# A change to a kernel

A Trainium2 kernel in raw Bass. Each change is traced through the code before it is run; then its result is given, and at the end why.

## The inputs

The reference program's inputs, by name, type and shape:

~~~text
L0_attn_x: float32 [2, 1024, 512]
L0_attn_Wq: float32 [512, 512]
L0_attn_bq: float32 [512]
L0_attn_Wk: float32 [128, 512]
L0_attn_bk: float32 [128]
L0_attn_Wv: float32 [128, 512]
L0_attn_bv: float32 [128]
L0_attn_Wo: float32 [512, 512]
L0_attn_bo: float32 [512]
L0_ffn_gate_w: float32 [1408, 512]
L0_ffn_up_w: float32 [1408, 512]
L0_ffn_down_w: float32 [512, 1408]
L0_ffn_gate_s: float32 [1408]
L0_ffn_up_s: float32 [1408]
L0_ffn_down_s: float32 [512]
~~~

## The kernel

This version passes the check below. Parts that the changes do not touch are left out, as marked.

~~~python
import itertools
from contextlib import ExitStack
import numpy as np
import concourse.bass as bass
import concourse.mybir as mybir
F32 = mybir.dt.float32
F32R = mybir.dt.float32r
BF16 = mybir.dt.bfloat16
ALU = mybir.AluOpType
ACT = mybir.ActivationFunctionType
AX = mybir.AxisListType
B, T, D = 2, 1024, 512
NKV, HD, F = 8, 16, 1408
KT = D // 128
FI = F // 128
NG = B * NKV
LEAD = 4
NP_ = 8
QPART = (0, 1, 0)
KPART = (0, 0, 1)
NC_ = 16 * len(KPART)
class Count:
    def __init__(self, sem):
        self.sem, self.v = sem, 0
    def add(self, n=1):
        self.v += n
        return (self, self.v)
    def now(self):
        return (self, self.v)
class Queue:
    def __init__(self):
        self.items, self.seen = [], {}
        self.exact, self.full = None, None
    def wait(self, *points):
        for c, v in points:
            if v > self.seen.get(c, 0):
                self.seen[c] = v
                self.items.append(lambda e, c=c, v=v: e.wait_ge(c.sem, v))
    def do(self, fn, c=None, n=1):
        if c is None:
            self.items.append(fn)
            return None
        self.items.append(lambda e: fn(e).then_inc(c.sem, n))
        return c.add(n)
    def run(self, e, flag):
        for f in self.items:
            f(e)
        low_bits = e.value_load(flag)
        with e.If(low_bits > 0):
            for f in self.full:
                f(e)
        with e.Else():
            for f in self.exact:
                f(e)
def post_ln_layer(nc, xT_d, x_d, wqk_d, wv_d, bqk_d, bv_d, wo_d, bo_d, wf_d, gs_d, us_d, ds_d,
                  cos_d, sin_d, id_d, sw_d, out_d):
    mscr = nc.dram_tensor("mscr", [2, 2, 4, 512], F32, kind="Internal").ap()
    pscr = nc.dram_tensor("pscr", [2 * 5, 2, 128, 1024], F32, kind="Internal").ap()
    vscr = nc.dram_tensor("vscr", [8, 256, 1024], F32, kind="Internal").ap()
    rscr = nc.dram_tensor("rscr", [8, 8, 1024], F32, kind="Internal").ap()
    with ExitStack() as ctx:
        def sb(name, shape, dt=F32):
            return ctx.enter_context(nc.sbuf_tensor(name, shape, dt))
        counts = []
        def count(name):
            counts.append(Count(ctx.enter_context(nc.semaphore(name))))
            return counts[-1]
        wo = sb("wo", [128, KT, 512])
        x1a = sb("x1a", [128, 8, 512])
        x1b = sb("x1b", [128, 8, 512])
        ds = sb("ds", [128, 512])
        bv = sb("bv", [128, 128])
        bqk = sb("bqk", [128, 5])
        gs = sb("gs", [128, FI])
        us = sb("us", [128, FI])
        ident = sb("ident", [128, 128])
        half = sb("half", [128, 8])
        st = sb("st", [128, 4, 6])
        mv = sb("mv", [128, 4, 2])
        ve = sb("ve", [128, 2, 4])
        nmx = sb("nmx", [128, 2, 16])
        msp = sb("msp", [128, 32], F32R)
        mrow = sb("mrow", [128, 2, 32])
        dn = sb("dn", [128, 64])
        rn = sb("rn", [128, 64])
        lowb = sb("lowb", [128, 1])
        ones = sb("ones", [128, 1])
        flag = sb("flag", [1, 1], mybir.dt.int32)
        base_a = nc.sbuf_base
        A = sb("A", [128, 17152])
        wqk = A[:, 0:2560].rearrange("p (m k c) -> p m k c", m=5, k=KT)
        wv = A[:, 2560:3072].rearrange("p (k c) -> p k c", k=KT)
        xT = A[:, 3072:7168].rearrange("p (h k t) -> p h k t", h=2, k=KT)
        cosT = A[:, 7168:8192]
        sinT = A[:, 8192:9216]
        qraw = [A[:, 9216 + 1024 * i:10240 + 1024 * i] for i in range(2)]
        qrots = [A[:, 11264 + 1024 * i:12288 + 1024 * i] for i in range(2)]
        bo = A[:, 13312:13824]
        swap = A[:, 13824:13952]
        wf = A[:, 0:16896].rearrange("p (i j c) -> p i j c", i=FI, j=3)
        NB_ = 9216 + 512 * NP_ + 2208 + 1024 + 6144 + 1024
        base = nc.sbuf_base
        Bn = sb("Bn", [128, NB_])
        def at(name, off, shape, dt=F32):
            return nc.alloc_sbuf_tensor_at(name, shape, dt, offset=base + off)
        o = 0
        Qt, Kt = [], []
        for i in range(3):
            Qt.append(at(f"Qt{i}", 4 * o, [128, 2, 1024], F32R))
            Kt.append(at(f"Kt{i}", 4 * o + 8192, [128, 1024], F32R))
            o += 3072
        Pb = [Bn[:, o + 512 * i:o + 512 * i + 512] for i in range(NP_)]
# ... lines 113 to 119 left out
        AT = [Bn[:, o + 1024 * i:o + 1024 * i + 1024] for i in range(6)]
        o += 6144
        RB = Bn[:, o:o + 1024]
        o += 1024
        assert o == NB_
        PSA = ctx.enter_context(nc.psum_tensor("PSA", [128, 4, 512], F32))
        PS2 = ctx.enter_context(nc.psum_tensor("PS2", [128, 3, 512], F32))
        PV = ctx.enter_context(nc.psum_tensor("PV", [128, 512], F32))
        sp, pe, act, dve, pool = (Queue() for _ in range(5))
        def load(dst, src, name, q=sp):
            c = count(name)
            return q.do(lambda e: e.dma_start(dst, src), c, 16)
        r_wqk = [None] * 5
        r_xT = [[None, None], [None, None]]
        r_xT[0][0] = load(xT[:, 0], xT_d[0, 0], "l_xT0")
        r_wqk[4] = load(wqk[:, 4], wqk_d[:, 4], "l_wk", act)
        r_xT[0][1] = load(xT[:, 1], xT_d[0, 1], "l_xT1")
        r_bqk = load(bqk[:, :], bqk_d, "l_bqk", act)
        r_wqk[0] = load(wqk[:, 0], wqk_d[:, 0], "l_wq0")
        r_swap = load(swap, sw_d, "l_swap", act)
        r_sin = load(sinT, sin_d, "l_sin")
        r_cos = load(cosT, cos_d, "l_cos")
        r_wv = load(wv, wv_d, "l_wv")
        r_bv = load(bv[:, :], bv_d, "l_bv")
        for m in (1, 2, 3):
            r_wqk[m] = load(wqk[:, m], wqk_d[:, m], f"l_wq{m}")
        r_id = load(ident[:, :], id_d, "l_id2")
        r_late = {}
        def load_late(*names):
            where = {"wo": (wo[:, :, :], wo_d), "bo": (bo, bo_d), "ds": (ds[:, :], ds_d), "gs": (gs[:, :], gs_d),
                     "us": (us[:, :], us_d)}
            for nm in names:
                r_late[nm] = load(*where[nm], f"l_{nm}")
        def load_x(b, part):
            t = slice(2 * part, 2 * part + 2)
            r_late[f"x{b}{part}"] = load(x1[b][:, t, :], x_d[b][:, t, :], f"l_x{b}{part}")
# ... lines 156 to 166 left out
        def add_bo(b):
            pool.wait(r_late["bo"])
            for t in range(8):
                pool.wait(r_late[f"x{b}{t // 2}"])
                v = pool.do(lambda e, t=t: e.tensor_tensor(x1[b][:, t, :], x1[b][:, t, :], bo, ALU.add), c_xb)
            r_xb.append(v)
        c_fill = count("c_fill")
        c_rel = [count("c_rel0"), count("c_rel1")]
        ring = [1]
        def slot():
            s = 1 - ring[0]
            ring[0] = s
            pe.wait(c_rel[s].now())
            return s, PSA[:, 2 * s:2 * s + 2, :]
        c_ev = count("c_ev")
        c_rot = [count(f"c_rot{i}") for i in range(2)]
        c_rp = count("c_rp")
        c_hm = count("c_hm")
# ... lines 185 to 187 left out
        qn = [0]
        free_raw = [(), ()]
        c_parts = [count(f"c_parts{i}") for i in range(2)]
        r_parts = {}
        last_xT = {}
        r_idle = []
        def product(ps, b, m, h, k, c):
            pe.wait(r_wqk[m], r_xT[b][h])
            last_xT[b] = pe.do(lambda e: e.matmul(ps, wqk[:, m, k, :], xT[:, h, k, :], start=(k == 0), stop=(k == KT - 1)),
                               c)
            return last_xT[b]
        def project(b, m, idle=False):
            s, ps = (None, PS2[:, 0:2, :]) if idle else slot()
            if idle:
                pe.wait(r_idle[-1])
            for h in range(2):
                for k in range(KT):
                    r = product(ps[:, h, :], b, m, h, k, c_fill if (h, k) == (1, KT - 1) else None)
                    if idle and (h, k) != (1, KT - 1):
                        yield
            i = qn[0] % 2
            qn[0] += 1
            raw, qrot = qraw[i], qrots[i]
            act.wait(r, r_bqk, *free_raw[i])
            r_ev = act.do(lambda e: e.activation(raw.rearrange("p (a t) -> p a t", a=2), ps, ACT.Identity,
                                                 bias=bqk[:, m:m + 1]), c_ev if idle else c_rel[s])
            if idle:
                r_idle.append(r_ev)
            sp.wait(r_ev)
            sp.do(lambda e: e.dma_start(qrot[0:64, :], raw[64:128, :]), c_rot[i], 16)
            r_rot = sp.do(lambda e: e.dma_start(qrot[64:128, :], raw[0:64, :]), c_rot[i], 16)
            pool.wait(r_ev, r_rot, r_cos, r_sin)
            pool.do(lambda e: e.tensor_tensor(raw, raw, cosT, ALU.mult), c_rpp)
            r = pool.do(lambda e: e.tensor_tensor(qrot, qrot, sinT, ALU.mult), c_rpp)
            pool.wait(r)
            r = pool.do(lambda e: e.tensor_tensor(raw, raw, qrot, ALU.add), c_rpp)
            yield
            act.wait(r)
            r = act.do(lambda e: e.copy(qrot.bitcast(F32R), raw), c_hm)
            pool.wait(r)
            r = pool.do(lambda e: e.tensor_tensor(raw, raw, qrot, ALU.subtract), c_rpp)
            yield
            sp.wait(r)
            write_parts(b, m, i)
        def write_parts(b, m, i):
            for a, part in enumerate((qrots[i], qraw[i])):
                r_parts[b, m] = sp.do(lambda e, a=a, part=part: e.dma_start(pscr[5 * b + m, a], part), c_parts[i], 16)
            free_raw[i] = (r_parts[b, m],)
        c_swp = count("c_swp")
        c_cs = count("c_cs")
        c_lo = count("c_lo")
        def turn_pairs(i, h, bank, r_ev):
            cols = slice(512 * h, 512 * h + 512)
            raw, qrot, cos, sin = (x[:, cols] for x in (qraw[i], qrots[i], cosT, sinT))
            pe.wait(r_ev, r_swap)
            r_sw = pe.do(lambda e: e.matmul(bank, swap, raw, start=True, stop=True), c_swp)
            pool.wait(r_ev, r_sw, r_cos)
            r_c = pool.do(lambda e: e.tensor_tensor(raw, raw, cos, ALU.mult), c_cs)
            dve.wait(r_sw, r_sin)
            r_free = dve.do(lambda e: e.tensor_tensor(qrot, bank, sin, ALU.mult), c_rp)
            dve.wait(r_free, r_c)
            r = dve.do(lambda e: e.tensor_tensor(raw, raw, qrot, ALU.add), c_rp)
            act.wait(r)
            r_hi = act.do(lambda e: e.copy(qrot.bitcast(F32R), raw), c_hm)
            dve.wait(r_hi)
            r_lo = dve.do(lambda e: e.tensor_tensor(raw, raw, qrot, ALU.subtract), c_lo)
            return r_hi, r_lo, r_free
        def values(b, idle=False):
            s, ps = (None, PS2[:, 0:2, :]) if idle else slot()
            if idle:
                pe.wait(r_idle[-1])
            pe.wait(r_wv)
            for t in range(8):
                pe.wait(r_xT[b][t // 4])
                for k in range(KT):
                    last = t == 7 and k == KT - 1
                    r = pe.do(lambda e, t=t, k=k: e.matmul(
                        ps[:, t // 4, 128 * (t % 4):128 * (t % 4) + 128],
                        xT[:, t // 4, k, 128 * (t % 4):128 * (t % 4) + 128], wv[:, k, :],
                        start=(k == 0), stop=(k == KT - 1)), c_fill if last else None)
                if idle and t < 7:
                    yield
            last_xT[b] = r
            dve.wait(r, r_bv, r_cst)
            for h in range(2):
                v = dve.do(lambda e, h=h: e.tensor_tensor(
                    Vp[:, b, 4 * h:4 * h + 4, :, 0:HD],
                    ps[:, h, :].rearrange("p (t v c) -> p t v c", t=4, v=NKV),
                    bv[:, :].rearrange("p (o v c) -> p o v c", o=1, v=NKV).to_broadcast([128, 4, NKV, HD]),
                    ALU.add), c_v if idle or h == 0 else c_rel[s])
            r_vp[b] = v
            if idle:
                r_idle.append(v)
            yield
        r_vp = {}
        c_mr = [count(f"c_mr{i}") for i in range(3)]
        r_s2last = {}
        r_rep = {}
        def gather(n):
            b, kv = divmod(n, NKV)
            i = n % 3
            if n >= 3:
                sp.wait(r_s2last[n - 3])
            sp.wait(r_parts[b, 4])
            h0 = 4 * (kv % 2)
            ks = pscr[5 * b + 4].rearrange("a (r h) t -> a r h t", h=8)[:, :, kv, :]
            qs = pscr[5 * b + kv // 2].rearrange("a (r h) t -> a r h t", h=8)
            for p in (0, 64):
                for j in range(3):
                    sp.do(lambda e, p=p, j=j: e.dma_start(
                        Kt[i][p + 16 * j:p + 16 * j + 16, :].bitcast(F32), ks[KPART[j]]), c_rep[i], 16)
            sp.wait(r_parts[b, kv // 2])
            for p in (0, 64):
                h = h0 + p // 32
                for j in range(3):
                    v = sp.do(lambda e, p=p, h=h, j=j: e.dma_start(
                        Qt[i][p + 16 * j:p + 16 * j + 16, :, :].bitcast(F32), qs[QPART[j], :, h:h + 2, :]),
                        c_rep[i], 16)
            r_rep[n, 0] = r_rep[n, 1] = v
        c_rep0 = [count(f"c_rep0{h}") for h in range(2)]
        def gather_k0(r_hi, r_lo):
            for q, part, j, r in ((sp, 0, 0, r_hi), (act, 0, 1, r_hi), (sp, 1, 2, r_lo)):
                q.wait(r)
                src = (qrots, qraw)[part][0][0:128:8, :]
                for p in (0, 64):
                    free = q.do(lambda e, p=p, j=j, src=src: e.dma_start(
                        Kt[0][p + 16 * j:p + 16 * j + 16, :].bitcast(F32), src), c_rep0[0], 16)
            return free
        def gather_q0(qh, r_hi, r_lo):
            cols = slice(512 * qh, 512 * qh + 512)
            for part, j, r in ((0, 0, r_hi), (0, 2, r_hi), (1, 1, r_lo)):
                for g in range(4):
                    q = act if qh == 0 and g >= 2 else sp
                    q.wait(r)
                    p = 64 * (g // 2) + 16 * j
                    v = q.do(lambda e, p=p, g=g, part=part: e.dma_start(
                        Qt[0][p:p + 16, g % 2, cols].bitcast(F32), (qrots, qraw)[part][1][g:128:8, cols]),
                        c_rep0[qh], 16)
            r_rep[0, qh] = v
        c_mx = count("c_mx")
        c_ms = count("c_ms")
        c_md = [count(f"c_md{i}") for i in range(2)]
        r_mr = {}
        def maxima(n, g, qt):
            i = n % 3
            s, ps = slot()
            pe.wait(r_rep[n, qt // 4])
            for h in range(2):
                p = 64 * (g // 2)
                r = pe.do(lambda e, h=h, p=p: e.matmul(
                    ps[:, h, :], Qt[i][p:p + NC_, g % 2, 128 * qt:128 * qt + 128],
                    Kt[i][p:p + NC_, 512 * h:512 * h + 512], start=True, stop=True),
                          c_fill if h == 1 else None)
                if h == 0:
                    yield
            dve.wait(r)
            hh = 2 * n + qt // 4
            if hh >= 2:
                dve.wait(r_msp[hh - 2])
            c0 = 4 * g + qt % 4
            r_mxs[hh, s] = dve.do(lambda e: e.tensor_reduce(nmx[:, hh % 2, c0:c0 + 1], ps, AX.XY, ALU.max,
                                                            negate=True), c_rel[s])
        r_mxs = {}
        r_msp = {}
        def turn_max(hh):
# ... lines 353 to 366 left out
            if hh >= 2:
                sp.wait(r_mr[hh - 2])
            out = mscr[hh % 2].rearrange("a g (t b c) -> b (a g t) c", t=4, b=4)
            r_mw[hh] = sp.do(lambda e: e.dma_start(out, mrow[:, hh % 2, :]), c_md[hh % 2], 16)
# ... lines 371 to 394 left out
        r_den = {}
        def scores(n, qh, kt, g):
            i = n % 3
            c = s2n[0]
            s2n[0] += 1
            pe.wait(r_exp[c - 3] if c >= 3 else r_idle[-1])
            pe.wait(r_mr[2 * n + qh], r_rep[n, qh])
            rows = slice(64 * (g // 2), 64 * (g // 2) + NC_ + 2)
            r = pe.do(lambda e: e.matmul(PS2[:, c % 3, :], Kt[i][rows, 128 * kt:128 * kt + 128],
                                         Qt[i][rows, g % 2, 512 * qh:512 * qh + 512], start=True, stop=True), c_s2)
            r_s2last[n] = r
            act.wait(r)
            if c >= NP_:
                act.wait(r_pv[(c - NP_) // 4])
            r_exp[c] = act.do(lambda e: e.activation(Pb[c % NP_], PS2[:, c % 3, :], ACT.Exp, scale=0.25), c_exp)
        def weigh(u):
            n, w = divmod(u, 16)
            qh, kt = divmod(w, 8)
            b, kv = divmod(n, NKV)
            if kt == 0:
                pe.wait(r_vp[b])
                if u >= 8:
                    pe.wait(r_pve[2 * n + qh - 1])
            for g in range(4):
                c = 4 * u + g
# ... lines 420 to 426 left out
            if kt == 7:
                finish(n, qh, r)
        def finish(n, qh, r):
            b, kv = divmod(n, NKV)
            h = 2 * n + qh
# ... lines 432 to 443 left out
        def regroup(kc):
            sp.wait(*r_num[4 * kc + 2], *r_num[4 * kc + 3])
            if kc >= 1:
                sp.wait(r_recip[kc - 1])
            src = vscr[kc].rearrange("(h r) t -> h r t", r=32)
            r = sp.do(lambda e: e.dma_start(dn[:, :], src[:, 16, :].rearrange("h (a c) -> h a c", c=64)), c_dr, 16)
            dve_later.append((kc, r))
            if kc >= 6:
                sp.wait(r_pj[0])
            r_nr[kc] = sp.do(lambda e: e.dma_start(AT[kc % 6], src[:, 0:16, :]), c_nr[kc % 2], 16)
# ... lines 454 to 480 left out
        r_x1 = {}
        def normalise(dst, src, r_src, done, then):
            n = len(src)
            dve.wait(*r_src, *last_ln)
# ... lines 485 to 518 left out
        def whole(*gens):
            for g in gens:
                for _ in g:
                    pass
        def spread(gen, n, w, gaps):
            blocks.setdefault((n, w), []).append(gen)
            u = 16 * n + w
            for gap in gaps:
                u += gap
                background.setdefault(divmod(u, 16), []).append(lambda: next(gen, None))
        blocks = {}
        cur = [0]
        background = {}
        def put(n, w, f):
            background.setdefault((n, w), []).append(f)
        pe.wait(r_v1)
        for _ in range(3):
            pe.do(lambda e: e.matmul(PV[:, :], Vflat[:, 0:128], Vflat[:, 0:512], start=True, stop=True))
        banks = [slot()[1], slot()[1]]
        def fill(i, h, ks=range(KT)):
            m = (4, 0)[i]
            for k in ks:
                r = product(banks[i][:, h, :], 0, m, h, k, c_fill if k == KT - 1 else None)
            if ks[-1] < KT - 1:
                return None
            act.wait(r, r_bqk)
            return act.do(lambda e: e.activation(qraw[i][:, 512 * h:512 * h + 512], banks[i][:, h, :], ACT.Identity,
                                                 bias=bqk[:, m:m + 1]), c_ev if h == 0 else c_rel[i])
        qn[0] = 2
        r_k = [fill(0, 0), fill(0, 1)]
        r_part = [turn_pairs(0, h, PS2[:, h, :], r_k[h]) for h in range(2)]
        r_q = [fill(1, 0)]
        fill(1, 1, range(1))
        gather_k0(*r_part[1][0:2])
        r_part.append(turn_pairs(1, 0, PS2[:, 2, :], r_q[0]))
        gather_q0(0, *r_part[2][0:2])
        r_q.append(fill(1, 1, range(1, KT)))
        r_part.append(turn_pairs(1, 1, PV[:, :], r_q[1]))
        r_idle.append(r_part[3][2])
        vals, second = values(0, True), project(0, 1, True)
        next(vals)
        gather_q0(1, *r_part[3][0:2])
        for i, m in enumerate((4, 0)):
            sp.wait(r_part[2 * i + 1][1])
            write_parts(0, m, i)
            free_raw[i] += (c_rep0[0].now(), c_rep0[1].now())
        gather(1)
        stream = [(n, qt, g) for n in range(NG) for qh in range(2) for qt in range(4 * qh, 4 * qh + 4)
                  for g in (2, 0, 3, 1)]
        def steps():
            for k, (n, qt, g) in enumerate(stream):
                yield from maxima(n, g, qt)
                if k % 16 == 15:
                    turn_max(k // 16)
                yield
        halves = steps()
        def advance(k):
            for _ in range(k):
                next(halves, None)
        fine = itertools.chain(vals, second)
        for k in range(8):
            advance(4)
            next(fine, None)
        for k in range(LEAD):
            advance(4)
            next(fine, None)
        for _ in range(16 - 1 - 8 - LEAD):
            next(fine, None)
        put(0, 2, lambda: next(second, None))
        put(0, 4, lambda: next(second, None))
        put(0, 0, lambda: load_late("wo", "bo", "ds", "gs", "us"))
        for part in range(4):
            put(part // 2, 8 * (part % 2), lambda part=part: load_x(0, part))
            put(2 + part // 2, 8 * (part % 2), lambda part=part: load_x(1, part))
        put(1, 10, lambda: add_bo(0))
        put(3, 10, lambda: add_bo(1))
        spread(project(0, 2), 0, 9, (6, 2))
        spread(project(0, 3), 1, 10, (6, 2))
        def load_b1():
            sp.wait(last_xT[0])
            for h in range(2):
                r_xT[1][h] = load(xT[:, h], xT_d[1, h], f"l_xTb{h}")
        put(4, 0, load_b1)
        spread(project(1, 4), 4, 8, (6, 2))
        spread(project(1, 0), 5, 4, (6, 2))
        spread(values(1), 6, 14, ())
        for m in (1, 2, 3):
            spread(project(1, m), 2 * m + 5 - m // 2, 2, (6, 2))
        r_w = {}
        def load_ffn(i):
            sp.wait(last_xT[1])
            if i >= 4:
                sp.wait(r_parts[1, 2], r_parts[1, 3], r_xb[1])
            r_w[i] = load(wf[:, i], wf_d[:, i], f"l_wf{i}")
# ... lines 613 to 617 left out
        def add_low(i):
            low = wf[:, i].rearrange("p j c -> p (j c)").bitcast(U16).rearrange("p (j c two) -> p j c two", j=3, two=2)
            pool.wait(r_w[i])
            if i == 0:
                pool.wait(r_pj[0])
            for j in range(3):
                pool.wait(*r_low[-1:])
                dst = lowsum if (i, j) == (0, 0) else lowf
                r_low.append(pool.do(lambda e, j=j, dst=dst: e.tensor_copy(dst, low[:, j, :, 0]), c_low))
                if dst is lowf:
                    pool.wait(r_low[-1])
                    r_low.append(pool.do(lambda e: e.tensor_tensor(lowsum, lowsum, lowf, ALU.add), c_low))
        def low_bits():
            dve.wait(r_low[-1])
            r = dve.do(lambda e: e.tensor_reduce(lowb[:, :], lowsum, AX.X, ALU.max), c_flag)
            r_low.append(r)
            yield
            s, ps = slot()
            pe.wait(r, r_cst)
            r = pe.do(lambda e: e.matmul(ps[0:1, 0, 0:1], lowb[:, :], ones[:, :], start=True, stop=True), c_fill)
            dve.wait(r)
            r = dve.do(lambda e: e.tensor_scalar(flag[:, :], ps[0:1, 0, 0:1], 0.0, None, ALU.is_gt), c_rel[s])
            for q in (sp, pe, act, dve, pool):
                q.wait(r)
            yield
        for t2 in range(4):
            spread(out_project(0, t2), 9, 3 + 2 * t2, (1,))
        for n in range(NG):
            if n + 2 < NG:
                put(n, {0: 10, 6: 5}.get(n, 3), lambda n=n: gather(n + 2))
        for i in range(FI):
            w = 11 * 16 + 14 + i if i < 4 else 12 * 16 + 13 + 2 * (i - 4)
            put(w // 16, w % 16, lambda i=i: load_ffn(i))
            w = 12 * 16 + 4 + 3 * i
            put(w // 16, w % 16, lambda i=i: add_low(i))
# ... lines 653 to 655 left out
        U = 16 * NG
        SPLIT = U - 13
        def unit(u, fill=None):
            if u < U:
                n, w = divmod(u, 16)
# ... lines 661 to 693 left out
        c_wr = [[count(f"c_wr{i}_{p}") for p in range(2)] for i in range(FI)]
        def bank(t):
            return PS2[:, t, :] if t < 3 else PV[:, :]
        sg = [at("sg0", 8192, [128, 512])[:, :], at("sg1", 28672, [128, 512])[:, :]]
# ... lines 698 to 705 left out
        hTf = [at(f"hTf{i}", 30720 + 2048 * i, [128, 512])[:, :] for i in range(3)]
        def copy_weights(i, part, *waits):
            sp.wait(r_w[i], *waits)
            for j in ((0, 1), (2,))[part]:
                r_wr[i, part] = sp.do(lambda e, j=j: e.dma_start(wr[i][j][:, :].bitcast(F32), wf[:, i, j]),
                                      c_wr[i][part], 16)
        r_wr = {}
        free_b = []
        def feed_forward(exact):
# ... lines 715 to 831 left out
            def down(tb, i):
                q = tb * FI + i
                if i == 0:
                    pe.wait(*([r_exp[4 * U - 1], r_pve[2 * NG - 1]] if tb == 0 else r_zf[tb - 1]))
                    if exact and tb == 0:
                        pe.wait(r_bank[2])
                for t in range(4):
                    r = down_tile(tb, i, t, c_dn if t == 3 else None)
                r_dn[q] = r
# ... lines 841 to 869 left out
                def scale(t):
                    dve.wait(got[t], *r_zd[t // 2])
                    r = dve.do(lambda e: e.tensor_tensor(zz[t], bank(t), ds[:, :], ALU.mult), c_z)
                    q, c = (dve, c_z) if t == 3 else (pool, c_za)
                    q.wait(r)
                    r_add[t] = q.do(lambda e: e.tensor_tensor(zz[t], zz[t], x1[1][:, 4 + t, :], ALU.add), c)
                def measure(t):
                    dve.wait(r_add[t])
                    r = dve.do(lambda e: e.bn_stats(st[:, t, :], zz[t]), c_st)
                    dve.wait(r)
                    r = dve.do(lambda e: e.bn_aggr(mv[:, t, :], st[:, t, :]), c_st)
                    pool.wait(r)
                    r = pool.do(lambda e: e.tensor_scalar(ve[:, 0, t:t + 1], mv[:, t, 1:2], 1e-5, None, ALU.add), c_ve)
                    pool.wait(r)
                    r_pow[t] = pool.do(lambda e: e.tensor_tensor(ve[:, 1, t:t + 1], ve[:, 0, t:t + 1],
                                                                 half[:, 0:1], ALU.pow), c_ve)
                def store(t):
                    dve.wait(r_pow[t])
                    r = dve.do(lambda e: e.tensor_scalar(zz[t], zz[t], mv[:, t, 0:1], ve[:, 1, t:t + 1],
                                                         ALU.subtract, ALU.mult), c_o)
                    sp.wait(r)
                    t0 = 512 * 3 + 128 * t
                    sp.do(lambda e: e.dma_start(out_d[t0:t0 + 128, :], zz[t]), c_out[t // 2], 16)
# ... lines 893 to 924 left out
            OP = 5 if exact else 3
# ... lines 926 to 955 left out
            last_norm()
            sp.wait(*(c.now() for c in (*c_out, *c_num, *c_md, *c_parts, c_rw)))
        queues = (sp, pe, act, dve, pool)
        for i, waits in enumerate(((r_s2last[NG - 2],), (r_s2last[NG - 2], r_pv[8 * 16 - 1]), (r_pj[0],), ())):
            copy_weights(i, 0, *waits, *((r_low[-1],) if i == 3 else ()))
            if 1 <= i < 3:
                copy_weights(i, 1, *((r_low[-1],) if i == 2 else ()))
        common = [q.items for q in queues]
        before = [c.v for c in counts], [dict(q.seen) for q in queues], ring[0], list(last_ln), s2n[0]
# ... lines 965 to 980 left out
        def _(e):
            sp.run(e, flag[0:1, 0:1])
        @block.tensor
        def _(e):
            pe.run(e, flag[0:1, 0:1])
        @block.scalar
        def _(e):
            act.run(e, flag[0:1, 0:1])
        @block.vector
        def _(e):
            dve.run(e, flag[0:1, 0:1])
        @block.gpsimd
        def _(e):
            pool.run(e, flag[0:1, 0:1])
def kernel(**inputs):
    import concourse.bacc as bacc
    from concourse.bass_utils import run_bass_kernel_spmd
    g = {k: np.asarray(v) for k, v in inputs.items()}
    x = g["L0_attn_x"]
    perm = np.array([16 * h + 8 * a + d for a in range(2) for d in range(8) for h in range(8)])
    wqk = np.concatenate([g["L0_attn_Wq"].reshape(4, 128, D)[:, perm], g["L0_attn_Wk"][perm][None]])
    bqk = np.concatenate([g["L0_attn_bq"].reshape(4, 128)[:, perm], g["L0_attn_bk"][perm][None]])
    rows = lambda v, n=128: np.ascontiguousarray(np.broadcast_to(v[None, :], (n, v.shape[0])))
    inv = (np.float32(1) / np.power(np.float32(10000), np.arange(0, 16, 2, dtype=np.float32) / np.float32(16)))
    ang = (inv.astype(np.float32)[:, None] * np.arange(T, dtype=np.float32)[None]).astype(np.float64)
    cos, sin = np.cos(ang).astype(np.float32), np.sin(ang).astype(np.float32)
    cosT = np.concatenate([np.repeat(cos, 8, 0)] * 2)
    sinT = np.concatenate([np.repeat(-sin, 8, 0), np.repeat(sin, 8, 0)])
    wgu = lambda w: w.reshape(FI, 128, KT, 128).transpose(3, 0, 2, 1).reshape(128, FI, 512)
    arrays = {
        "xT": x.transpose(0, 2, 1).reshape(B, KT, 128, 2, 512).transpose(0, 3, 2, 1, 4),
        "x": x.reshape(B, 8, 128, D).transpose(0, 2, 1, 3),
        "wqk": wqk.reshape(5, 128, KT, 128).transpose(3, 0, 2, 1),
        "wv": g["L0_attn_Wv"].reshape(128, KT, 128).transpose(2, 1, 0),
        "bqk": bqk.T,
        "bv": rows(g["L0_attn_bv"]),
        "wo": g["L0_attn_Wo"].T.reshape(KT, 128, D).transpose(1, 0, 2),
        "bo": rows(g["L0_attn_bo"]),
        "wf": np.stack([wgu(g["L0_ffn_gate_w"]), wgu(g["L0_ffn_up_w"]),
                        g["L0_ffn_down_w"].reshape(D, FI, 128).transpose(2, 1, 0)], 2),
        "gs": g["L0_ffn_gate_s"].reshape(FI, 128).T,
        "us": g["L0_ffn_up_s"].reshape(FI, 128).T,
        "ds": rows(g["L0_ffn_down_s"]),
        "cosT": cosT,
        "sinT": sinT,
        "ident": np.eye(128, dtype=np.float32),
        "swap": np.roll(np.eye(128, dtype=np.float32), 64, 0),
    }
    arrays = {f"in_{k}": np.ascontiguousarray(v) for k, v in arrays.items()}
    nc = bacc.Bacc("TRN2", target_bir_lowering=False, num_devices=1)
    args = [nc.dram_tensor(k, v.shape, mybir.dt.from_np(v.dtype), kind="ExternalInput").ap()
            for k, v in arrays.items()]
    out = nc.dram_tensor("out_dram", (B * T, D), F32, kind="ExternalOutput").ap()
    post_ln_layer(nc, *args, out)
    r = run_bass_kernel_spmd(nc, [arrays], core_ids=[0])
    return r.results[0]["out_dram"].reshape(B, T, D)
~~~

## The check

Each version is built for the chip and then run in the instruction-level simulator with its race detector on. The run must end, and the outputs must be finite and agree with the reference within bounds. A version can fail by a data race, a semaphore race, a deadlock, NaN or inf, wrong values, a read of memory that it has not written, or a refusal by the build. The simulator fills memory that was never written with NaN and refuses most reads of bytes that still belong to an earlier tile.

## Change 1, to the kernel above

~~~diff
--- before.py
+++ after.py
@@ -1,4 +1,3 @@
-import itertools
 from contextlib import ExitStack
 import numpy as np
 import concourse.bass as bass
@@ -53,7 +52,7 @@
             for f in self.exact:
                 f(e)
 def post_ln_layer(nc, xT_d, x_d, wqk_d, wv_d, bqk_d, bv_d, wo_d, bo_d, wf_d, gs_d, us_d, ds_d,
-                  cos_d, sin_d, id_d, sw_d, out_d):
+                  cos_d, sin_d, id_d, sw_d, sel_d, out_d):
     mscr = nc.dram_tensor("mscr", [2, 2, 4, 512], F32, kind="Internal").ap()
     pscr = nc.dram_tensor("pscr", [2 * 5, 2, 128, 1024], F32, kind="Internal").ap()
     vscr = nc.dram_tensor("vscr", [8, 256, 1024], F32, kind="Internal").ap()
@@ -85,7 +84,7 @@
         rn = sb("rn", [128, 64])
         lowb = sb("lowb", [128, 1])
         ones = sb("ones", [128, 1])
-        flag = sb("flag", [1, 1], mybir.dt.int32)
+        flag = sb("flag", [1, 8], mybir.dt.int32)
         base_a = nc.sbuf_base
         A = sb("A", [128, 17152])
         wqk = A[:, 0:2560].rearrange("p (m k c) -> p m k c", m=5, k=KT)
@@ -97,12 +96,17 @@
         qrots = [A[:, 11264 + 1024 * i:12288 + 1024 * i] for i in range(2)]
         bo = A[:, 13312:13824]
         swap = A[:, 13824:13952]
+        sel_in = A[:, 13952:14720]
+        rcos = [A[:, 15488 + 512 * i:16000 + 512 * i] for i in range(3)]
         wf = A[:, 0:16896].rearrange("p (i j c) -> p i j c", i=FI, j=3)
         NB_ = 9216 + 512 * NP_ + 2208 + 1024 + 6144 + 1024
         base = nc.sbuf_base
         Bn = sb("Bn", [128, NB_])
         def at(name, off, shape, dt=F32):
             return nc.alloc_sbuf_tensor_at(name, shape, dt, offset=base + off)
+        sel = at("sel", base_a - base + 4 * 14720, [128, 6, 128], F32R)
+        hi_r = [at(f"hi_r{i}", base_a - base + 4 * (11264 + 1024 * i), [128, 1024], F32R) for i in range(2)]
+        lo_r = [at(f"lo_r{i}", base_a - base + 4 * (9216 + 1024 * i), [128, 1024], F32R) for i in range(2)]
         o = 0
         Qt, Kt = [], []
         for i in range(3):
@@ -137,6 +141,7 @@
         r_bqk = load(bqk[:, :], bqk_d, "l_bqk", act)
         r_wqk[0] = load(wqk[:, 0], wqk_d[:, 0], "l_wq0")
         r_swap = load(swap, sw_d, "l_swap", act)
+        r_sel = load(sel_in.rearrange("p (m c) -> p m c", m=6), sel_d, "l_sel", act)
         r_sin = load(sinT, sin_d, "l_sin")
         r_cos = load(cosT, cos_d, "l_cos")
         r_wv = load(wv, wv_d, "l_wv")
@@ -196,23 +201,30 @@
             last_xT[b] = pe.do(lambda e: e.matmul(ps, wqk[:, m, k, :], xT[:, h, k, :], start=(k == 0), stop=(k == KT - 1)),
                                c)
             return last_xT[b]
-        def project(b, m, idle=False):
-            s, ps = (None, PS2[:, 0:2, :]) if idle else slot()
-            if idle:
-                pe.wait(r_idle[-1])
+        def project(b, m, banks=None, after=()):
+            if banks is None:
+                s, ps = slot()
+                banks = [ps[:, h, :] for h in range(2)]
+            else:
+                s = None
+                pe.wait(*after)
             for h in range(2):
                 for k in range(KT):
-                    r = product(ps[:, h, :], b, m, h, k, c_fill if (h, k) == (1, KT - 1) else None)
-                    if idle and (h, k) != (1, KT - 1):
+                    r = product(banks[h], b, m, h, k, c_fill if (h, k) == (1, KT - 1) else None)
+                    if s is None and (h, k) != (1, KT - 1):
                         yield
             i = qn[0] % 2
             qn[0] += 1
             raw, qrot = qraw[i], qrots[i]
             act.wait(r, r_bqk, *free_raw[i])
-            r_ev = act.do(lambda e: e.activation(raw.rearrange("p (a t) -> p a t", a=2), ps, ACT.Identity,
-                                                 bias=bqk[:, m:m + 1]), c_ev if idle else c_rel[s])
-            if idle:
+            if s is None:
+                for h in range(2):
+                    r_ev = act.do(lambda e, h=h: e.activation(raw[:, 512 * h:512 * h + 512], banks[h], ACT.Identity,
+                                                              bias=bqk[:, m:m + 1]), c_ev)
                 r_idle.append(r_ev)
+            else:
+                r_ev = act.do(lambda e: e.activation(raw.rearrange("p (a t) -> p a t", a=2), ps, ACT.Identity,
+                                                     bias=bqk[:, m:m + 1]), c_rel[s])
             sp.wait(r_ev)
             sp.do(lambda e: e.dma_start(qrot[0:64, :], raw[64:128, :]), c_rot[i], 16)
             r_rot = sp.do(lambda e: e.dma_start(qrot[64:128, :], raw[0:64, :]), c_rot[i], 16)
@@ -236,26 +248,45 @@
         c_swp = count("c_swp")
         c_cs = count("c_cs")
         c_lo = count("c_lo")
-        def turn_pairs(i, h, bank, r_ev):
-            cols = slice(512 * h, 512 * h + 512)
-            raw, qrot, cos, sin = (x[:, cols] for x in (qraw[i], qrots[i], cosT, sinT))
+        def cols_of(i, h):
+            return [x[:, 512 * h:512 * h + 512] for x in (qraw[i], qrots[i], cosT, sinT)]
+        def swap_pairs(i, h, bank, r_ev):
+            raw = cols_of(i, h)[0]
             pe.wait(r_ev, r_swap)
-            r_sw = pe.do(lambda e: e.matmul(bank, swap, raw, start=True, stop=True), c_swp)
-            pool.wait(r_ev, r_sw, r_cos)
-            r_c = pool.do(lambda e: e.tensor_tensor(raw, raw, cos, ALU.mult), c_cs)
+            return pe.do(lambda e: e.matmul(bank, swap, raw, start=True, stop=True), c_swp)
+        def cosines(i, h, dst, r_ev):
+            raw, _, cos, _ = cols_of(i, h)
+            pool.wait(r_ev, r_cos)
+            return pool.do(lambda e: e.tensor_tensor(dst, raw, cos, ALU.mult), c_cs)
+        def sines(i, h, bank, rc, r_sw, r_c):
+            raw, qrot, _, sin = cols_of(i, h)
             dve.wait(r_sw, r_sin)
             r_free = dve.do(lambda e: e.tensor_tensor(qrot, bank, sin, ALU.mult), c_rp)
             dve.wait(r_free, r_c)
-            r = dve.do(lambda e: e.tensor_tensor(raw, raw, qrot, ALU.add), c_rp)
+            return r_free, dve.do(lambda e: e.tensor_tensor(raw, rc, qrot, ALU.add), c_rp)
+        def split(i, h, r, q, c):
+            raw, qrot, _, _ = cols_of(i, h)
             act.wait(r)
-            r_hi = act.do(lambda e: e.copy(qrot.bitcast(F32R), raw), c_hm)
-            dve.wait(r_hi)
-            r_lo = dve.do(lambda e: e.tensor_tensor(raw, raw, qrot, ALU.subtract), c_lo)
-            return r_hi, r_lo, r_free
-        def values(b, idle=False):
+            hi, lo = (x[i][:, 512 * h:512 * h + 512] for x in (hi_r, lo_r))
+            r = act.do(lambda e: e.copy(hi, raw), c_hm)
+            q.wait(r)
+            return q.do(lambda e: e.tensor_tensor(lo, raw, qrot, ALU.subtract), c)
+        c_sel = count("c_sel")
+        c_pick = [count(f"c_pick{i}") for i in range(2)]
+        def pick(i, h, m0, bank, r):
+            pe.wait(r, r_selr)
+            for j, x in enumerate((hi_r, lo_r)):
+                v = pe.do(lambda e, j=j, x=x: e.matmul(bank, sel[:, m0 + j, :], x[i][:, 512 * h:512 * h + 512],
+                                                       start=(j == 0), stop=(j == 1)), c_sel if j else None)
+            return v
+        def place(q, dst, src, r):
+            q.wait(r)
+            if q is act:
+                return q.do(lambda e: e.copy(dst, src), c_pick[0])
+            return q.do(lambda e: e.tensor_copy(dst, src), c_pick[1])
+        def values(b, idle=False, after=()):
             s, ps = (None, PS2[:, 0:2, :]) if idle else slot()
-            if idle:
-                pe.wait(r_idle[-1])
+            pe.wait(*after)
             pe.wait(r_wv)
             for t in range(8):
                 pe.wait(r_xT[b][t // 4])
@@ -276,8 +307,6 @@
                     bv[:, :].rearrange("p (o v c) -> p o v c", o=1, v=NKV).to_broadcast([128, 4, NKV, HD]),
                     ALU.add), c_v if idle or h == 0 else c_rel[s])
             r_vp[b] = v
-            if idle:
-                r_idle.append(v)
             yield
         r_vp = {}
         c_mr = [count(f"c_mr{i}") for i in range(3)]
@@ -303,27 +332,7 @@
                     v = sp.do(lambda e, p=p, h=h, j=j: e.dma_start(
                         Qt[i][p + 16 * j:p + 16 * j + 16, :, :].bitcast(F32), qs[QPART[j], :, h:h + 2, :]),
                         c_rep[i], 16)
-            r_rep[n, 0] = r_rep[n, 1] = v
-        c_rep0 = [count(f"c_rep0{h}") for h in range(2)]
-        def gather_k0(r_hi, r_lo):
-            for q, part, j, r in ((sp, 0, 0, r_hi), (act, 0, 1, r_hi), (sp, 1, 2, r_lo)):
-                q.wait(r)
-                src = (qrots, qraw)[part][0][0:128:8, :]
-                for p in (0, 64):
-                    free = q.do(lambda e, p=p, j=j, src=src: e.dma_start(
-                        Kt[0][p + 16 * j:p + 16 * j + 16, :].bitcast(F32), src), c_rep0[0], 16)
-            return free
-        def gather_q0(qh, r_hi, r_lo):
-            cols = slice(512 * qh, 512 * qh + 512)
-            for part, j, r in ((0, 0, r_hi), (0, 2, r_hi), (1, 1, r_lo)):
-                for g in range(4):
-                    q = act if qh == 0 and g >= 2 else sp
-                    q.wait(r)
-                    p = 64 * (g // 2) + 16 * j
-                    v = q.do(lambda e, p=p, g=g, part=part: e.dma_start(
-                        Qt[0][p:p + 16, g % 2, cols].bitcast(F32), (qrots, qraw)[part][1][g:128:8, cols]),
-                        c_rep0[qh], 16)
-            r_rep[0, qh] = v
+            r_rep[n, 0] = r_rep[n, 1] = (v,)
         c_mx = count("c_mx")
         c_ms = count("c_ms")
         c_md = [count(f"c_md{i}") for i in range(2)]
@@ -331,7 +340,7 @@
         def maxima(n, g, qt):
             i = n % 3
             s, ps = slot()
-            pe.wait(r_rep[n, qt // 4])
+            pe.wait(*r_rep[n, qt // 4])
             for h in range(2):
                 p = 64 * (g // 2)
                 r = pe.do(lambda e, h=h, p=p: e.matmul(
@@ -398,7 +407,7 @@
             c = s2n[0]
             s2n[0] += 1
             pe.wait(r_exp[c - 3] if c >= 3 else r_idle[-1])
-            pe.wait(r_mr[2 * n + qh], r_rep[n, qh])
+            pe.wait(r_mr[2 * n + qh], *r_rep[n, qh])
             rows = slice(64 * (g // 2), 64 * (g // 2) + NC_ + 2)
             r = pe.do(lambda e: e.matmul(PS2[:, c % 3, :], Kt[i][rows, 128 * kt:128 * kt + 128],
                                          Qt[i][rows, g % 2, 512 * qh:512 * qh + 512], start=True, stop=True), c_s2)
@@ -534,35 +543,85 @@
         pe.wait(r_v1)
         for _ in range(3):
             pe.do(lambda e: e.matmul(PV[:, :], Vflat[:, 0:128], Vflat[:, 0:512], start=True, stop=True))
+        act.wait(r_sel)
+        r_selr = act.do(lambda e: e.copy(sel[:, :, :], sel_in.rearrange("p (m c) -> p m c", m=6)), c_pick[0])
         banks = [slot()[1], slot()[1]]
-        def fill(i, h, ks=range(KT)):
+        def fill(i, h, *ks):
             m = (4, 0)[i]
             for k in ks:
                 r = product(banks[i][:, h, :], 0, m, h, k, c_fill if k == KT - 1 else None)
-            if ks[-1] < KT - 1:
-                return None
+            return r
+        def evacuate(i, h, r):
             act.wait(r, r_bqk)
-            return act.do(lambda e: e.activation(qraw[i][:, 512 * h:512 * h + 512], banks[i][:, h, :], ACT.Identity,
-                                                 bias=bqk[:, m:m + 1]), c_ev if h == 0 else c_rel[i])
+            raw = cols_of(i, h)[0]
+            return act.do(lambda e: e.activation(raw, banks[i][:, h, :], ACT.Identity,
+                                                 bias=bqk[:, (4, 0)[i]:(4, 0)[i] + 1]), c_ev)
+        def place_k(h, r):
+            v = []
+            for p, q in ((0, act), (64, dve)):
+                v.append(place(q, Kt[0][p:p + NC_, 512 * h:512 * h + 512], banks[0][p:p + NC_, h, :], r))
+            return v
+        r = fill(0, 0, 0, 1, 2, 3)
+        e_k0 = evacuate(0, 0, r)
+        x_k0 = cosines(0, 0, rcos[0], e_k0)
+        fill(0, 1, 0, 1)
+        w_k0 = swap_pairs(0, 0, PS2[:, 0, :], e_k0)
+        r = fill(0, 1, 2, 3)
+        e_k1 = evacuate(0, 1, r)
+        x_k1 = cosines(0, 1, rcos[1], e_k1)
+        _, r = sines(0, 0, PS2[:, 0, :], rcos[0], w_k0, x_k0)
+        d_k0 = split(0, 0, r, dve, c_lo)
+        fill(1, 0, 0)
+        w_k1 = swap_pairs(0, 1, PS2[:, 1, :], e_k1)
+        f_k1, r = sines(0, 1, PS2[:, 1, :], rcos[1], w_k1, x_k1)
+        fill(1, 0, 1)
+        p_k0 = pick(0, 0, 0, banks[0][:, 0, :], d_k0)
+        place_k(0, p_k0)
+        d_k1 = split(0, 1, r, dve, c_lo)
+        r = fill(1, 0, 2, 3)
+        e_q0 = evacuate(1, 0, r)
+        x_q0 = cosines(1, 0, rcos[2], e_q0)
+        fill(1, 1, 0)
+        p_k1 = pick(0, 1, 0, banks[0][:, 1, :], d_k1)
+        v_k = place_k(1, p_k1)
+        w_q0 = swap_pairs(1, 0, PS2[:, 2, :], e_q0)
+        _, r = sines(1, 0, PS2[:, 2, :], rcos[2], w_q0, x_q0)
+        d_q0 = split(1, 0, r, dve, c_lo)
+        r = fill(1, 1, 1, 2, 3)
+        v_q0 = []
+        for a, q in ((0, act), (1, dve)):
+            p_q = pick(1, 0, 2 + 2 * a, PS2[:, a, :], d_q0)
+            v_q0.append(place(q, Qt[0][:, a, 0:512], PS2[:, a, :], p_q))
+        r_rep[0, 0] = (*v_k, *v_q0)
+        e_q1 = evacuate(1, 1, r)
+        pe.wait(*v_k, e_q1)
         qn[0] = 2
-        r_k = [fill(0, 0), fill(0, 1)]
-        r_part = [turn_pairs(0, h, PS2[:, h, :], r_k[h]) for h in range(2)]
-        r_q = [fill(1, 0)]
-        fill(1, 1, range(1))
-        gather_k0(*r_part[1][0:2])
-        r_part.append(turn_pairs(1, 0, PS2[:, 2, :], r_q[0]))
-        gather_q0(0, *r_part[2][0:2])
-        r_q.append(fill(1, 1, range(1, KT)))
-        r_part.append(turn_pairs(1, 1, PV[:, :], r_q[1]))
-        r_idle.append(r_part[3][2])
-        vals, second = values(0, True), project(0, 1, True)
-        next(vals)
-        gather_q0(1, *r_part[3][0:2])
-        for i, m in enumerate((4, 0)):
-            sp.wait(r_part[2 * i + 1][1])
-            write_parts(0, m, i)
-            free_raw[i] += (c_rep0[0].now(), c_rep0[1].now())
-        gather(1)
+        def second_half():
+            raw, qrot, cos, sin = cols_of(1, 1)
+            w = swap_pairs(1, 1, PV[:, :], e_q1)
+            act.wait(w)
+            r = act.do(lambda e: e.copy(qrot, PV[:, :]), c_ev)
+            pool.wait(w, r)
+            pool.do(lambda e: e.tensor_tensor(raw, raw, cos, ALU.mult), c_cs)
+            r = pool.do(lambda e: e.tensor_tensor(qrot, qrot, sin, ALU.mult), c_cs)
+            pool.wait(r)
+            r = pool.do(lambda e: e.tensor_tensor(raw, raw, qrot, ALU.add), c_cs)
+            yield
+            d = split(1, 1, r, pool, c_cs)
+            yield
+            v = []
+            for a, bank in ((0, PS2[:, 2, :]), (1, PV[:, :])):
+                p = pick(1, 1, 2 + 2 * a, bank, d)
+                v.append(place(act, Qt[0][:, a, 512:1024], bank, p))
+            r_rep[0, 1] = v
+            sp.wait(d_k1)
+            write_parts(0, 4, 0)
+            sp.wait(d_q0, d)
+            write_parts(0, 0, 1)
+            free_raw[0] += (p_k1,)
+            free_raw[1] += (p,)
+            gather(1)
+            yield
         stream = [(n, qt, g) for n in range(NG) for qh in range(2) for qt in range(4 * qh, 4 * qh + 4)
                   for g in (2, 0, 3, 1)]
         def steps():
@@ -575,24 +634,41 @@
         def advance(k):
             for _ in range(k):
                 next(halves, None)
-        fine = itertools.chain(vals, second)
-        for k in range(8):
+        half1 = second_half()
+        vals = values(0, True, v_q0)
+        advance(4)
+        next(half1)
+        next(vals)
+        for k in range(7):
             advance(4)
-            next(fine, None)
+            if k == 2:
+                next(half1)
+            if k == 4:
+                next(half1)
+                fine = project(0, 1, (PS2[:, 2, :], PV[:, :]), r_rep[0, 1])
+            if k < 4:
+                next(vals)
+                next(vals, None)
+            else:
+                next(fine)
+                next(fine)
+        second = fine
+        third = project(0, 2, (PS2[:, 0, :], PS2[:, 1, :]), (r_vp[0],))
+        fine = [second, second, *[third] * 8]
         for k in range(LEAD):
             advance(4)
-            next(fine, None)
-        for _ in range(16 - 1 - 8 - LEAD):
-            next(fine, None)
-        put(0, 2, lambda: next(second, None))
-        put(0, 4, lambda: next(second, None))
+            for _ in range(3 if k < 2 else 2):
+                next(fine.pop(0))
+        put(0, 3, lambda: next(second))
+        put(0, 5, lambda: next(second, None))
+        put(0, 7, lambda: next(third))
+        put(0, 9, lambda: next(third, None))
         put(0, 0, lambda: load_late("wo", "bo", "ds", "gs", "us"))
         for part in range(4):
             put(part // 2, 8 * (part % 2), lambda part=part: load_x(0, part))
             put(2 + part // 2, 8 * (part % 2), lambda part=part: load_x(1, part))
         put(1, 10, lambda: add_bo(0))
         put(3, 10, lambda: add_bo(1))
-        spread(project(0, 2), 0, 9, (6, 2))
         spread(project(0, 3), 1, 10, (6, 2))
         def load_b1():
             sp.wait(last_xT[0])
@@ -636,7 +712,7 @@
             pe.wait(r, r_cst)
             r = pe.do(lambda e: e.matmul(ps[0:1, 0, 0:1], lowb[:, :], ones[:, :], start=True, stop=True), c_fill)
             dve.wait(r)
-            r = dve.do(lambda e: e.tensor_scalar(flag[:, :], ps[0:1, 0, 0:1], 0.0, None, ALU.is_gt), c_rel[s])
+            r = dve.do(lambda e: e.tensor_scalar(flag[0:1, 0:1], ps[0:1, 0, 0:1], 0.0, None, ALU.is_gt), c_rel[s])
             for q in (sp, pe, act, dve, pool):
                 q.wait(r)
             yield
@@ -992,6 +1068,16 @@
         @block.gpsimd
         def _(e):
             pool.run(e, flag[0:1, 0:1])
+def select_rows():
+    sel = np.zeros((128, 6, 128), np.float32)
+    for s in range(2):
+        for j in range(3):
+            for r in range(16):
+                row = 64 * s + 16 * j + r
+                sel[8 * r, KPART[j], row] = 1
+                for a in range(2):
+                    sel[8 * r + 2 * s + a, 2 + 2 * a + QPART[j], row] = 1
+    return sel
 def kernel(**inputs):
     import concourse.bacc as bacc
     from concourse.bass_utils import run_bass_kernel_spmd
@@ -1025,6 +1111,7 @@
         "sinT": sinT,
         "ident": np.eye(128, dtype=np.float32),
         "swap": np.roll(np.eye(128, dtype=np.float32), 64, 0),
+        "sel": select_rows(),
     }
     arrays = {f"in_{k}": np.ascontiguousarray(v) for k, v in arrays.items()}
     nc = bacc.Bacc("TRN2", target_bir_lowering=False, num_devices=1)
~~~

### Trace

**Step 1. The hunks.**
- `itertools` goes. A `sel_d` argument and an input `sel` [128,6,128] arrive, and `flag` becomes [1,8].
- In A: `sel_in` 13952:14720, `sel` at 14720 (F32R), `rcos` 15488:17024. Aliases `hi_r` and `lo_r` lie over `qrots` and `qraw`.
- `project` takes `banks` and `after`. `values` takes `after` and leaves `r_idle`.
- `turn_pairs` becomes `swap_pairs`, `cosines`, `sines` and `split`. `gather_k0`, `gather_q0` and `c_rep0` give way to `pick` and `place` (`c_sel`, `c_pick`).
- `r_rep` entries become tuples (a list for `r_rep[0, 1]`), starred in `maxima` and `scores`.
- The start-up is rewritten: `second_half`, a new prefetch loop, and `project(0, 2)` moved into PS2.

**Step 2. Addresses.** 6*128 = 768, so `sel_in` ends at 14720 and `sel` at 15488. Three `rcos` of 512 end at 17024, under 17152. `swap` ends at 13952. `hi_r` starts at 11264 and `lo_r` at 9216, matching `qrots` and `qraw`.

`at` adds `base`, so the address is `base_a + 4*col`, which is right only if `base_a` is where A starts. A 4-byte last tensor before `base_a` could leave a gap if the allocator rounds A's start up to 32 bytes. The new `flag` is 32 bytes, so under that rule no gap remains, and with no rounding there is none either.

Space: A 68608 + Bn 94848 + wo 8192 + x1a and x1b 32768 = 204416. The small tensors add 4404 and `flag` 32, making 208852 of about 212,800. Per-tensor padding would add a few hundred bytes at most; it fits.

Later, `wf[:, 9]` and `wf[:, 10]` overwrite the columns of `sel_in` and `sel` and most of `rcos`. `load_ffn` waits `last_xT[1]`, a far later PE instruction, after every pick.

**Step 3. Selection values.** For K, `sel[8 * r, KPART[j], row]` picks hi, hi, lo from partition 8r into rows 64s+16j+r. The removed code copied `[0:128:8]` with parts 0, 0, 1. For Q, partition 8r+2s+a goes to plane 2+2a+QPART[j], and g = 2s+a agrees with the removed `g:128:8`, p = 64*(g//2) and g%2. `pick` pairs plane m0 with hi and m0+1 with lo. Each of those output rows has a single 1, so values survive. The host's array order puts `sel` after `swap`, as in the signature.

**Step 4. Operands.** `sel`, `hi_r` and `lo_r` are F32R and written as F32R by ACT copies or a subtraction, so PE reads bytes written under those names. Pool touches only SBUF: in `second_half` ACT first copies PV to `qrot`. K copies cover partitions 0:48 and 64:112.

ACT and DVE read the same `banks[0]` bank together in `place_k`. Is that a collision? The Trainium skill's PSUM page says collisions are per bank and 32-partition quadrant; quadrants 0,1 and 2,3 differ. The Q copies use two banks. Closed.

**Step 5. Start-up order and deadlock.** PE: K0 fill, half of K1, swap K0 (waits `e_k0`), rest of K1, one Q0 product, swap K1, another product, pick K0 (`d_k0`), rest of Q0, one Q1 product, pick K1 (`d_k1`), swap Q0, rest of Q1, two Q picks (`d_q0`).

ACT: sel copy, e_k0, e_k1, hi K0, place K0, hi K1, e_q0, place K1, hi Q0, place Q0, e_q1. DVE: sines K0, lo K0, sines K1, place K0, lo K1, place K1, sines Q0, lo Q0, place Q0.

ACT's place K0 needs pick K0, which needs lo K0, earlier on DVE, and swap K1, which needs only `e_k1`. ACT's e_q0 needs products after pick K0. hi Q0 needs sines Q0, after place K1 on DVE. No cycle.

Hazards: `sines` overwrites `raw` after `r_sw` and `r_c`, so both readers are done. `pick` overwrites `banks[0][:, h]` after `d_k`, which follows the evacuation through cosines, sines and split. Q picks overwrite PS2 banks 0 and 1 after `d_q0`, behind both K sines on DVE.

**Step 6. Lost slot releases.** The second evacuation used to increment `c_rel[i]`; all now use `c_ev`. Maxima's first `slot()` therefore waits for 0. Does anything protect the banks? `pe.wait(*v_k, e_q1)` covers the ACT and DVE reads of slot 0 and ACT's reads of slot 1. The first maxima also wait on `r_rep[0, 0]`. `c_pick[0]` and `c_ev` are ACT only, `c_pick[1]` DVE only, `c_cs` Pool only, so no wait is met by mixed increments.

**Step 7. second_half.** Pool reads `sin` with no `r_sin` wait. It waits `w`, a PE instruction behind PE's wait for `d_q0`, which is behind DVE's `dve.wait(r_sw, r_sin)`. Ordered.

Picks go to PS2[2], read by sines Q0 before `d_q0`, and to PV, read by the ACT copy before `d`. `write_parts(0, 4, 0)` waits `d_k1`; the other waits `d_q0` and `d`. `free_raw` gains `p_k1` and `p`, the last PE reads of those pairs; hi and lo are both covered.

**Step 8. Qt rows 48 and up.** The Q copies write all 128 partitions, so zeros land on 48, 49, 112 and 113, where scores read maximum rows. Could they land after those? The maxima of a half wait that half's copies, and the maximum rows come from them. The reload lines in `turn_max` and after are left out, but `mscr`'s last dimension of 512 fits one half each. Kt's rows 48 and 49 are not touched by the 48-row copies. Their initialisation is left out; a Pool one precedes `x_k0`, which DVE waits for before `d_k0`, and a DVE one is in queue order.

**Step 9. Generator counts.** `vals` has eight yields. Calls are one, then two for k=0..3; call 8 sets `r_vp[0]` and call 9 has a default. `half1` runs at the start, k=2 and k=4. `r_rep[0, 1]` is set at k=4, while stream item 16, the first to need it, comes in the LEAD loop after 8 × 2 = 16 items.

`second` gets 6 calls in k=4..6, then two; its call 8 evacuates. `third` gets 8 across 1+3+2+2, so its evacuation is also emitted. The list holds 10 and 3+3+2+2 pops 10. Call 9 yields and call 10 has `None`. `gather(2)` at (0,10) follows `second`'s end at (0,5); `gather(4)` at (2,3) follows `third`'s at (0,9).

**Step 10. PS2 and PV handover.** `values` waits `v_q0` (PS2 0,1). `second` waits `r_rep[0, 1]` (PS2[2], PV). `third` waits `r_vp[0]`. The first scores wait `r_idle[-1]`, third's last `c_ev`, behind second's on ACT, so PS2 and PV are both free before scores and weigh. Buffer index: `second` uses 0, `third` 1, `project(0, 3)` 0, each waiting its `free_raw`.

**Step 11. Weighing.** No fault was found. The riskiest new access is maxima's reuse of slots without `c_rel`, closed by `pe.wait(*v_k, e_q1)`. What remains uncertain is the unprinted initialisation and maximum reload, and the two-engine read of one bank. The forecast is a pass.

Verdict before the run: it passes the check (chance of passing: 83 in 100).

### Result

The version read memory that it had not written, or went out of bounds.

~~~text
RuntimeError: Attempt to read data for sbuf tensor A (id: 27) accessed memory that's potentially conflicting with
  - hi_r0_50 (line 106, 
~~~

## Trying a fix

The message, cut after "(line 106,", refuses a read through `A` of bytes that conflict with `hi_r0`. `hi_r0` lies over `qrots[0]` at column 11264 of `A`. `sines` writes these bytes through `A`. `split` then writes them through `hi`, a slice of `hi_r`, and its subtraction reads them back as `qrot`, which is a slice of `A`. The wait on `r` orders the two but does not change the name. The old `qrot.bitcast(F32R)` kept both sides on `A`; the new `e.copy(hi, raw)` set the fault off. The start-up calls of `write_parts` repeat the slip: they read `qrots[i]` and `qraw[i]` after writes through `hi_r` and `lo_r`. A repair must read through the writing name, as F32. Moving `pick` onto `A` instead would give up the F32R tensors that the matmuls read. Later `project` calls write and read `A` only.

~~~diff
--- before.py
+++ after.py
@@ -242,6 +242,6 @@
             sp.wait(r)
             write_parts(b, m, i)
-        def write_parts(b, m, i):
-            for a, part in enumerate((qrots[i], qraw[i])):
+        def write_parts(b, m, i, parts=None):
+            for a, part in enumerate(parts or (qrots[i], qraw[i])):
                 r_parts[b, m] = sp.do(lambda e, a=a, part=part: e.dma_start(pscr[5 * b + m, a], part), c_parts[i], 16)
             free_raw[i] = (r_parts[b, m],)
@@ -271,5 +271,5 @@
             r = act.do(lambda e: e.copy(hi, raw), c_hm)
             q.wait(r)
-            return q.do(lambda e: e.tensor_tensor(lo, raw, qrot, ALU.subtract), c)
+            return q.do(lambda e: e.tensor_tensor(lo, raw, hi.bitcast(F32), ALU.subtract), c)
         c_sel = count("c_sel")
         c_pick = [count(f"c_pick{i}") for i in range(2)]
@@ -616,7 +616,7 @@
             r_rep[0, 1] = v
             sp.wait(d_k1)
-            write_parts(0, 4, 0)
+            write_parts(0, 4, 0, [x[0][:, :].bitcast(F32) for x in (hi_r, lo_r)])
             sp.wait(d_q0, d)
-            write_parts(0, 0, 1)
+            write_parts(0, 0, 1, [x[1][:, :].bitcast(F32) for x in (hi_r, lo_r)])
             free_raw[0] += (p_k1,)
             free_raw[1] += (p,)
~~~

The subtraction and both start-up stores now read through the names that wrote the bytes. Both halves of each pair are written through those names before its store. Counts, waits and space stay as they were. Later projections overwrite the full `raw` and `qrot` through `A` before reading them. The subtraction still reads `raw` through `A` while writing the same bytes through `lo_r`, and a fault further on may have been hidden, so some risk remains. Chance of passing: 77 in 100.

The patched version passed the check.

The run confirms that reads through the writing names satisfy the check; the patched version was not run on a chip. It only quiets the check: same bytes, waits and counts as before. No overlap or part of the change is given up. Writing and reading through `A` would also keep one name, but `pick` would give up its F32R tensors (not run). The `write_parts` hunks were not tested alone.

## Why change 1 failed

The rule comes from the message together with the stated check: the simulator refuses most reads through one tensor of bytes last written under another, whatever the waits.

The refused read is likely the one in `d_k0 = split(0, 0, r, dve, c_lo)`, the first of its kind. `sp.wait(d_k1)` and `sp.wait(d_q0, d)` already ordered the stores. A chip would read the intended bytes, so only the checker objects (not run on a chip).

The trace in hindsight. Step 4 stopped short. Its words "so PE reads bytes written under those names" are true, but it checked only the matmuls' reads of the aliases. The subtraction in `split` was never tested for its operand's name; step 5 lists it merely as "lo K0". Step 1 had noted that `hi_r` and `lo_r` lie over `qrots` and `qraw`, so the facts needed were at hand.

Step 7 repeated the omission. It closed `write_parts` on its waits and not on the names that its DMAs read. Step 11 then called the slot reuse the riskiest access, and its "No fault was found" and its forecast of a pass were wrong under this check. The patched version leaves every wait and count as it was and passes, so steps 5, 6 and 9 hold, as does the space sum in step 2.

To carry over. When a change lays a second tensor over existing columns and moves a write to it, list every later reader of those bytes, DMAs included, and check that each uses the name of the last writer; correct waits do not satisfy this check.
